# Splitting of the first FFN weight chunks into high and low parts, and the point where the early layer norms wait for them

A Trainium2 kernel in raw Bass, reviewed for correctness before it was run.

## The reference

~~~python
import numpy as np
import jax
import jax.numpy as jnp
def _softmax(x, axis=-1):
    return jax.nn.softmax(x, axis=axis)
def _gelu(x):
    return jax.nn.gelu(x, approximate=True)
def _silu(x):
    return jax.nn.silu(x)
def _sigmoid(x):
    return jax.nn.sigmoid(x)
def _layernorm(x, axis=-1, eps=1e-05):
    m = jnp.mean(x, axis=axis, keepdims=True)
    v = jnp.var(x, axis=axis, keepdims=True)
    return (x - m) / jnp.sqrt(v + eps)
def _scatter_add(tgt, idx, src, axis=0):
    return tgt.at[idx].add(src)
def _segment_sum(src, seg, n):
    return jax.ops.segment_sum(src, seg, n)
kernel_name = 'mk_macaron_d1_jaxref_r4_faade3'
def setup_inputs(seed: int=0):
    np.random.seed(seed)
    _w = jnp.asarray
    def _L0_attn_setup():
        import jax, jax.numpy as jnp
        import numpy as np
        B, S, H = (16, 128, 512)
        NH, NKV = (16, 4)
        HD = H // NH
        def _rope_tables(seq_len, dim, dtype):
            inv_freq = 1.0 / 10000.0 ** (jnp.arange(0, dim, 2, dtype=jnp.float32) / dim)
            t = jnp.arange(seq_len, dtype=jnp.float32)
            freqs = jnp.einsum('i,j->ij', t, inv_freq)
            emb = jnp.concatenate([freqs, freqs], axis=-1)
            cos = jnp.cos(emb)[None, None].astype(dtype)
            sin = jnp.sin(emb)[None, None].astype(dtype)
            return (cos, sin)
        def _rotate_half(x):
            x1, x2 = jnp.split(x, 2, axis=-1)
            return jnp.concatenate([-x2, x1], axis=-1)
        key = jax.random.key(seed)
        kx, kq, kk, kv, ko = jax.random.split(key, 5)
        x = jax.random.normal(kx, (B, S, H), dtype=jnp.float32)
        s = 0.02
        Wq = jax.random.normal(kq, (H, H), dtype=jnp.float32) * s
        Wk = jax.random.normal(kk, (NKV * HD, H), dtype=jnp.float32) * s
        Wv = jax.random.normal(kv, (NKV * HD, H), dtype=jnp.float32) * s
        Wo = jax.random.normal(ko, (H, H), dtype=jnp.float32) * s
        return {'x': x, 'Wq': Wq, 'Wk': Wk, 'Wv': Wv, 'Wo': Wo}
    _L0_attn_in = _L0_attn_setup()
    def _L0_ffn_setup():
        import jax, jax.numpy as jnp
        import numpy as np
        D = 512
        F = 352
        E = 8
        TOPK = 2
        N_SHARED = 2
        ROUTE_SCALE = 1.0
        def _swiglu(x, w1, w2, w3):
            return jax.nn.silu(x @ w1) * (x @ w3) @ w2
        key = jax.random.key(seed)
        ks = jax.random.split(key, 8)
        s = 0.02
        x = jax.random.normal(ks[0], (2, 256, D), dtype=jnp.float32)
        gate_w = jax.random.normal(ks[1], (D, E), dtype=jnp.float32) * s
        Fs = F * N_SHARED
        sw1 = jax.random.normal(ks[2], (D, Fs), dtype=jnp.float32) * s
        sw2 = jax.random.normal(ks[3], (Fs, D), dtype=jnp.float32) * s
        sw3 = jax.random.normal(ks[4], (D, Fs), dtype=jnp.float32) * s
        rw1 = jax.random.normal(ks[5], (E, D, F), dtype=jnp.float32) * s
        rw2 = jax.random.normal(ks[6], (E, F, D), dtype=jnp.float32) * s
        rw3 = jax.random.normal(ks[7], (E, D, F), dtype=jnp.float32) * s
        return {'x': x, 'gate_w': gate_w, 'sw1': sw1, 'sw2': sw2, 'sw3': sw3, 'rw1': rw1, 'rw2': rw2, 'rw3': rw3}
    _L0_ffn_in = _L0_ffn_setup()
    _d = {'L0_attn_x': _L0_attn_in['x'], 'L0_attn_Wq': _L0_attn_in['Wq'], 'L0_attn_Wk': _L0_attn_in['Wk'], 'L0_attn_Wv': _L0_attn_in['Wv'], 'L0_attn_Wo': _L0_attn_in['Wo'], 'L0_ffn_gate_w': _L0_ffn_in['gate_w'], 'L0_ffn_sw1': _L0_ffn_in['sw1'], 'L0_ffn_sw2': _L0_ffn_in['sw2'], 'L0_ffn_sw3': _L0_ffn_in['sw3'], 'L0_ffn_rw1': _L0_ffn_in['rw1'], 'L0_ffn_rw2': _L0_ffn_in['rw2'], 'L0_ffn_rw3': _L0_ffn_in['rw3']}
    _x0 = _d['L0_attn_x']
    _d['L0_attn_x'] = jax.random.normal(jax.random.fold_in(jax.random.key(seed), 1), (2, 1024, 512), dtype=_x0.dtype)
    del _x0
    return _d
def reference(L0_attn_x, L0_attn_Wq, L0_attn_Wk, L0_attn_Wv, L0_attn_Wo, L0_ffn_gate_w, L0_ffn_sw1, L0_ffn_sw2, L0_ffn_sw3, L0_ffn_rw1, L0_ffn_rw2, L0_ffn_rw3):
    def _L0_attn_ref(x, Wq, Wk, Wv, Wo):
        import jax, jax.numpy as jnp
        import numpy as np
        B, S, H = (16, 128, 512)
        NH, NKV = (16, 4)
        HD = H // NH
        def _rope_tables(seq_len, dim, dtype):
            inv_freq = 1.0 / 10000.0 ** (jnp.arange(0, dim, 2, dtype=jnp.float32) / dim)
            t = jnp.arange(seq_len, dtype=jnp.float32)
            freqs = jnp.einsum('i,j->ij', t, inv_freq)
            emb = jnp.concatenate([freqs, freqs], axis=-1)
            cos = jnp.cos(emb)[None, None].astype(dtype)
            sin = jnp.sin(emb)[None, None].astype(dtype)
            return (cos, sin)
        def _rotate_half(x):
            x1, x2 = jnp.split(x, 2, axis=-1)
            return jnp.concatenate([-x2, x1], axis=-1)
        b, s, _ = x.shape
        scaling = HD ** (-0.5)
        q = jnp.einsum('bsh,oh->bso', x, Wq).reshape(b, s, NH, HD).transpose(0, 2, 1, 3)
        k = jnp.einsum('bsh,oh->bso', x, Wk).reshape(b, s, NKV, HD).transpose(0, 2, 1, 3)
        v = jnp.einsum('bsh,oh->bso', x, Wv).reshape(b, s, NKV, HD).transpose(0, 2, 1, 3)
        cos, sin = _rope_tables(s, HD, x.dtype)
        q = q * cos + _rotate_half(q) * sin
        k = k * cos + _rotate_half(k) * sin
        rep = NH // NKV
        k = jnp.repeat(k, rep, axis=1)
        v = jnp.repeat(v, rep, axis=1)
        scores = jnp.einsum('bhqd,bhkd->bhqk', q, k) * scaling
        attn = jax.nn.softmax(scores, axis=-1)
        out = jnp.einsum('bhqk,bhkd->bhqd', attn, v)
        out = out.transpose(0, 2, 1, 3).reshape(b, s, H)
        return jnp.einsum('bsh,oh->bso', out, Wo)
    def _L0_ffn_ref(x, gate_w, sw1, sw2, sw3, rw1, rw2, rw3):
        import jax, jax.numpy as jnp
        import numpy as np
        D = 512
        F = 352
        E = 8
        TOPK = 2
        N_SHARED = 2
        ROUTE_SCALE = 1.0
        def _swiglu(x, w1, w2, w3):
            return jax.nn.silu(x @ w1) * (x @ w3) @ w2
        B, T, _ = x.shape
        xf = x.reshape(-1, D)
        N = xf.shape[0]
        y = _swiglu(xf, sw1, sw2, sw3)
        scores = jax.nn.softmax(xf @ gate_w, axis=-1)
        weights, indices = jax.lax.top_k(scores, TOPK)
        weights = weights * ROUTE_SCALE
        cw = jnp.zeros((N, E), dtype=xf.dtype).at[jnp.arange(N)[:, None], indices].add(weights)
        for e in range(E):
            h = _swiglu(xf, rw1[e], rw2[e], rw3[e])
            y = y + cw[:, e:e + 1] * h
        return y.reshape(B, T, D)
    x = L0_attn_x
    x = x + 0.5 * _L0_ffn_ref(_layernorm(x, axis=-1), L0_ffn_gate_w, L0_ffn_sw1, L0_ffn_sw2, L0_ffn_sw3, L0_ffn_rw1, L0_ffn_rw2, L0_ffn_rw3)
    x = x + _L0_attn_ref(_layernorm(x, axis=-1), L0_attn_Wq, L0_attn_Wk, L0_attn_Wv, L0_attn_Wo)
    x = x + 0.5 * _L0_ffn_ref(_layernorm(x, axis=-1), L0_ffn_gate_w, L0_ffn_sw1, L0_ffn_sw2, L0_ffn_sw3, L0_ffn_rw1, L0_ffn_rw2, L0_ffn_rw3)
    return x
_drawn_inputs = setup_inputs
def setup_inputs(seed=0):
    import zlib
    import numpy as np
    out = dict(_drawn_inputs(seed))
    spreads = {}
    factors = {'L0_attn_Wq': 8.0,
     'L0_attn_Wk': 8.0,
     'L0_attn_Wv': 8.0,
     'L0_attn_Wo': 8.0,
     'L0_ffn_gate_w': 5.597,
     'L0_ffn_rw1': 4.945,
     'L0_ffn_rw2': 4.833,
     'L0_ffn_rw3': 4.848}
    for name, (base, spread) in spreads.items():
        noise = np.random.default_rng([zlib.crc32(name.encode()), seed]).standard_normal(out[name].shape)
        drawn = base * np.exp(spread * noise) if base else spread * noise
        out[name] = jnp.asarray(drawn.astype(out[name].dtype))
    for name, factor in factors.items():
        out[name] = (out[name] * factor).astype(out[name].dtype)
    return out
~~~

## The kernel before

This version passed the check below.

~~~python
import numpy as np
import concourse.bass as bass
from concourse import mybir
P = 128
B, S, D = 2, 1024, 512
TOK = B * S
NT = TOK // P
DC = D // P
GRP = 512
NG = TOK // GRP
TPG = GRP // P
F, E, N_SHARED = 352, 8, 2
FS = F * N_SHARED
HID = FS + E * F
NCH = -(-HID // P)
SUPER = 4
NSUP = NCH // SUPER
SHARED_ONLY = FS // P
WCOL = 2 * D + D
NH, NKV = 16, 4
HD = D // NH
REP = NH // NKV
QT = S // P
SCALE = float(HD) ** -0.5
EPS = 1e-5
RSQRT_BITS = float(0x5F3759DF)
STK = 3 * HD
ROWS = STK + 2
VCOL = 2 * HD + 1
RING = 5
PBUF = 4
LAG = 4
F32 = mybir.dt.float32
F32R = mybir.dt.float32r
BF16 = mybir.dt.bfloat16
I32 = mybir.dt.int32
ALU = mybir.AluOpType
ACT = mybir.ActivationFunctionType
AX = mybir.AxisListType
def ACTIVATION(e, *args, **kw):
    return e.activation(*args, **kw)
def BN_AGGR(e, *args, **kw):
    return e.bn_aggr(*args, **kw)
def BN_STATS(e, *args, **kw):
    return e.bn_stats(*args, **kw)
def MATCH_REPLACE(e, *args, **kw):
    return e.match_replace(*args, **kw)
def MATMUL(e, *args, **kw):
    return e.matmul(*args, **kw)
def MAX(e, *args, **kw):
    return e.max(*args, **kw)
def MEMSET(e, *args, **kw):
    return e.memset(*args, **kw)
def RECIPROCAL(e, *args, **kw):
    return e.reciprocal(*args, **kw)
def SCALAR_TENSOR_TENSOR(e, *args, **kw):
    return e.scalar_tensor_tensor(*args, **kw)
def TENSOR_COPY(e, *args, **kw):
    return e.tensor_copy(*args, **kw)
def TENSOR_REDUCE(e, *args, **kw):
    return e.tensor_reduce(*args, **kw)
def TENSOR_SCALAR(e, *args, **kw):
    return e.tensor_scalar(*args, **kw)
def TENSOR_TENSOR(e, *args, **kw):
    return e.tensor_tensor(*args, **kw)
def TRANSPOSE(e, *args, **kw):
    return e.transpose(*args, **kw)
class Queue:
    def __init__(self, nc, ctx, name):
        self.sem = ctx.enter_context(nc.semaphore(f"{name}_done"))
        self.todo, self.count, self.seen = [], 0, {}
    def do(self, instruction, *args, tick=True, **kw):
        if tick:
            self.count += 1
            self.todo.append(lambda e: instruction(e, *args, **kw).then_inc(self.sem, 1))
        else:
            self.todo.append(lambda e: instruction(e, *args, **kw))
        return (self.sem, self.count) if tick else None
    def wait(self, *events):
        for event in events:
            if event is None:
                continue
            sem, value = event
            if self.seen.get(id(sem), 0) < value:
                self.seen[id(sem)] = value
                self.todo.append(lambda e, s=sem, v=value: e.wait_ge(s, v))
    def last(self):
        return (self.sem, self.count)
    def emit(self, engine):
        for step in self.todo:
            step(engine)
class Landing:
    def __init__(self, nc, ctx, name):
        self.sem, self.count = ctx.enter_context(nc.semaphore(name)), 0
    def start(self, queue, out, in_):
        self.count += 16
        queue.todo.append(lambda e: e.dma_start(out, in_).then_inc(self.sem, 16))
        return (self.sem, self.count)
def macaron(nc, ctx, x, ffn_w, gate_w, wqkv, wo, sel, rope, ident, comb, out):
    def place(name, shape, dt, at):
        at = -(-at // 32) * 32
        end = at + int(np.prod(shape[1:])) * (2 if dt == BF16 else 4)
        assert end <= nc.sbuf_usable_end, (name, end - nc.sbuf_usable_end)
        return nc.alloc_sbuf_tensor_at(name, list(shape), dt, offset=at), end
    QKV = D + 2 * NKV * HD
    x_at = -(-nc.sbuf_base // 64) * 64
    X, at = place("X", (P, NT, D), F32, x_at)
    identf, at = place("identf", (P, P), F32, at)
    identb, at = place("identb", (P, P), BF16, at)
    combS, at = place("combS", (VCOL, HD + 1), F32, at)
    mv, at = place("mv", (P, NT, 2), F32, at)
    stats, at = place("stats", (P, 2, 6), F32, at)
    rstd, at = place("rstd", (P, NT), F32, at)
    ve, at = place("ve", (P, NT), F32, at)
    nwt, at = place("nwt", (P, NT), F32, at)
    xt_at = -(-at // 32) * 32
    xTh, at = place("xTh", (P, B, DC, S), F32R, xt_at)
    xTl, at = place("xTl", (P, B, DC, S), F32R, at)
    xn_at = at
    xn, at = place("xn", (P, 2, D), F32, at)
    arena = at
    first_raw = [place(f"raw{k}", (P, WCOL), F32, xt_at + (DC * S * (1 + 2 * (k // 2)) + WCOL * (k % 2)) * 4)[0]
                 for k in range(RING - 1)]
    assert 2 * WCOL <= DC * S
    raw, at = place("raw", (P, WCOL), F32, arena)
    W, at = place("W", (P, RING, 2, WCOL), F32R, at)
    silu, at = place("silu", (P, 2, GRP), F32, at)
    hid, at = place("hid", (P, 2, GRP), F32, at)
    hidh, at = place("hidh", (P, 2, GRP), F32R, at)
    hidl, at = place("hidl", (P, 2, GRP), F32R, at)
    selS, at = place("selS", (P, NCH * P), BF16, at)
    cwT, at = place("cwT", (P, TOK), BF16, at)
    gf, at = place("gf", (P, DC, E), F32, at)
    gw, at = place("gw", (P, DC, VCOL), F32R, at)
    LT, at = place("LT", (P, GRP), F32, at)
    l16, at = place("l16", (P, NT, 2 * E), F32, at)
    r16, at = place("r16", (P, NT, 2 * E), F32, at)
    m8, at = place("m8", (P, NT, 8), F32, at)
    rmx, at = place("rmx", (P, NT), F32, at)
    rsm, at = place("rsm", (P, NT), F32, at)
    cw, at = place("cw", (P, NT, E), F32, at)
    cwb, at = place("cwb", (P, NT, P), BF16, at)
    KS, at = place("KS", (P, B, NKV, S), F32R, arena)
    V, at = place("V", (P, NT, NKV, VCOL), F32R, at)
    Wqkv, at = place("Wqkv", (P, 2, DC, QKV), F32R, at)
    qtok, at = place("qtok", (P, NT, D), F32, at)
    qtok_at = at - NT * D * 4
    OT, _ = place("OT", (P, GRP), F32, at)
    ropeS, _ = place("ropeS", (P, QT, 2, HD), F32, at)
    SPARE = 1
    wraw, at = place("wraw", (P, DC, QKV), F32, arena + WCOL * 4 * (1 + 2 * SPARE))
    assert at <= arena + WCOL * 4 * (1 + 2 * (SPARE + 1)) and at <= arena + B * NKV * S * 4
    qka, at = place("qka", (P, 2, NH + NKV, HD), F32, x_at)
    qkr, at = place("qkr", (P, 2, NH + NKV, HD), F32, at)
    kst, at = place("kst", (P, 2, NKV, STK), F32, at)
    assert at <= x_at + 2 * TPG * D * 4
    Ph, at = place("Ph", (P, PBUF, 2 * GRP), F32R, x_at)
    Pl, at = place("Pl", (P, PBUF, 2 * GRP), F32R, at)
    assert at <= x_at + NT * D * 4
    TS, at = place("TS", (P, 2, REP, STK), F32, xn_at)
    nmf, at = place("nmf", (P, 3 * REP, QT), F32, at)
    assert at <= arena
    quarter = DC * S * 4
    QS = [place(f"QS{i}", (P, REP, S), F32R, xt_at + quarter * (0, 2, 1)[i])[0] for i in range(3)]
    PT, at = place("PT", (P, 3, 2 * GRP), F32, xt_at + 3 * quarter)
    nm, at = place("nm", (P, 3 * REP, 2 * QT), F32, at)
    MT, at = place("MT", (2 * QT, 2, P), F32, at)
    rL, at = place("rL", (P, 2, TPG), F32, at)
    assert at <= xn_at
    Wo, at = place("Wo", (P, 2, DC, D), F32R, arena + WCOL * 4 * (1 + 2 * (RING - 1)))
    woraw, at = place("woraw", (P, D), F32, at)
    assert at <= qtok_at
    PS = ctx.enter_context(nc.psum_tensor("PS", [P, 8, GRP], F32))
    x_home = nc.dram_tensor("x_home", (TOK, D), F32, kind="Internal").ap()
    pe, act, dve, pool, sp = (Queue(nc, ctx, n) for n in ("pe", "act", "dve", "pool", "sp"))
    in_id, in_comb, in_gate, in_sel, in_rope = (Landing(nc, ctx, n) for n in
                                                ("in_id", "in_comb", "in_gate", "in_sel", "in_rope"))
    in_raw = Landing(nc, ctx, "in_raw")
    in_first = [Landing(nc, ctx, f"in_first{k}") for k in range(RING - 1)]
    in_wqkv = [Landing(nc, ctx, f"in_wqkv{c}") for c in range(DC)]
    in_wo = Landing(nc, ctx, "in_wo")
    in_x = [Landing(nc, ctx, f"in_x{g}") for g in range(NG)]
    in_m = [Landing(nc, ctx, f"in_m{i}") for i in range(3 * REP)]
    out_home = [Landing(nc, ctx, f"out_home{g}") for g in range(NG)]
    out_x = [Landing(nc, ctx, f"out_x{g}") for g in range(NG)]
    bank_free = [None] * 8
    def mm3(dst, lh, ll, rh, rl, first, last):
        pe.do(MATMUL, dst, lh, rh, start=first, stop=False, tick=False)
        pe.do(MATMUL, dst, lh, rl, start=False, stop=False, tick=False)
        return pe.do(MATMUL, dst, ll, rh, start=False, stop=last, tick=last)
    def group_rows(dram, g):
        return dram[g * GRP:(g + 1) * GRP, :].rearrange("(t p) d -> p t d", p=P)
    def group_of_X(g):
        return X[:, g * TPG:(g + 1) * TPG, :]
    def tile_columns(t):
        return t // QT, slice((t % QT) * P, (t % QT + 1) * P)
    id_in = in_id.start(sp, identf[:], ident)
    X_ready = [in_x[g].start(sp, group_of_X(g), group_rows(x, g)) if g < NG // 2 else None for g in range(NG)]
    dve.wait(id_in)
    identb_ready = dve.do(TENSOR_COPY, identb[:], identf[:])
    def to_columns(t, src, src_ready, bank):
        b, cols = tile_columns(t)
        pe.wait(src_ready, bank_free[bank], id_in)
        for c in range(DC):
            turned = pe.do(TRANSPOSE, PS[:, bank, c * P:(c + 1) * P], src[:, c * P:(c + 1) * P], identf[:],
                           tick=(c == DC - 1))
        tile = PS[:, bank, :].rearrange("p (c n) -> p c n", c=DC)
        act.wait(turned)
        hi = act.do(ACTIVATION, xTh[:, b, :, cols], tile, ACT.Copy)
        dve.wait(turned, hi)
        lo = dve.do(TENSOR_TENSOR, xTl[:, b, :, cols], tile, xTh[:, b, :, cols], ALU.subtract)
        bank_free[bank] = lo
        return turned, lo
    xn_free = [None, None]
    def layer_norm(g, ready, banks):
        ts = slice(g * TPG, (g + 1) * TPG)
        tiles = range(g * TPG, (g + 1) * TPG)
        dve.wait(X_ready[g])
        st = [None, None]
        for t in tiles:
            if t == tiles[TPG // 2]:
                yield
            st[t % 2] = dve.do(BN_STATS, stats[:, t % 2, :], X[:, t, :])
            dve.wait(st[t % 2])
            done = dve.do(BN_AGGR, mv[:, t, :], stats[:, t % 2, :])
        dve.wait(done)
        r = dve.do(TENSOR_SCALAR, ve[:, ts], mv[:, ts, 1], EPS, None, ALU.add)
        dve.wait(r)
        r = dve.do(TENSOR_SCALAR, rstd[:, ts].bitcast(I32), ve[:, ts].bitcast(I32), -0.5, RSQRT_BITS,
                   ALU.mult, ALU.add)
        for step in range(4):
            if step == 2:
                yield
            for p, q in ((rstd, rstd), (nwt, ve)):
                dve.wait(r)
                r = dve.do(TENSOR_TENSOR, nwt[:, ts], p[:, ts], q[:, ts], ALU.mult)
            dve.wait(r)
            r = dve.do(TENSOR_SCALAR, nwt[:, ts], nwt[:, ts], -0.5, 1.5, ALU.mult, ALU.add)
            dve.wait(r)
            r = dve.do(TENSOR_TENSOR, rstd[:, ts], rstd[:, ts], nwt[:, ts], ALU.mult)
        dve.wait(r)
        waiting = None
        for t in tiles:
            dve.wait(xn_free[t % 2])
            n = dve.do(TENSOR_SCALAR, xn[:, t % 2, :], X[:, t, :], mv[:, t, 0:1], rstd[:, t:t + 1],
                       ALU.subtract, ALU.mult)
            if waiting:
                yield
                xn_free[waiting[0] % 2], _ = to_columns(*waiting, banks[waiting[0] % len(banks)])
            waiting = (t, xn[:, t % 2, :], n)
        yield
        xn_free[t % 2], ready[g] = to_columns(*waiting, banks[t % len(banks)])
    def finish(steps):
        for _ in steps:
            pass
    def ffn(x_ready, norm, arena_free, first_slot, landing, slot_left, after_group, beside):
        w_ready, w_free, raw_free = [None] * NCH, [None] * RING, [None]
        def slot(k):
            return (first_slot + k) % RING
        def weights(k):
            buffer, land = landing[k] if landing and k < RING - 1 else (raw, in_raw)
            if buffer is raw:
                sp.wait(raw_free[0])
            got = land.start(sp, buffer[:], ffn_w[k])
            s = slot(k)
            pool.wait(got, w_free[s])
            hi = pool.do(TENSOR_COPY, W[:, s, 0, :], buffer[:])
            pool.wait(hi)
            w_ready[k] = pool.do(TENSOR_TENSOR, W[:, s, 1, :], buffer[:], W[:, s, 0, :], ALU.subtract)
            if buffer is raw:
                raw_free[0] = w_ready[k]
        for k in range(RING - 1):
            weights(k)
        yield
        sp.wait(*arena_free())
        pool.wait(*arena_free())
        got_gate = in_gate.start(sp, gf[:], gate_w)
        got_sel = in_sel.start(sp, selS[:], sel)
        weights(RING - 1)
        pool.wait(got_gate)
        z = pool.do(MEMSET, gw[:].bitcast(F32), 0.0)
        pool.wait(z)
        hi = pool.do(TENSOR_COPY, gw[:, :, 0:E], gf[:])
        pool.wait(hi)
        gate_ready = pool.do(TENSOR_TENSOR, gw[:, :, HD + 1:HD + 1 + E], gf[:], gw[:, :, 0:E], ALU.subtract)
        pad_ready = pool.do(MEMSET, l16[:], -1.0)
        z = pool.do(MEMSET, cwb[:], 0.0)
        pool.wait(z)
        ones_ready = pool.do(MEMSET, cwb[:, :, 3 * E:3 * E + 1], 1.0)
        cw_ready, lt_free = [None] * NG, [None]
        BG = 7
        def router(g):
            ts, gb, gs = slice(g * TPG, (g + 1) * TPG), g * GRP // S, slice(g * GRP % S, g * GRP % S + GRP)
            pe.wait(gate_ready, x_ready[g], bank_free[BG])
            for d in range(DC):
                for part in (xTh, xTl):
                    r = pe.do(MATMUL, PS[0:VCOL, BG, :], gw[:, d, :], part[:, gb, d, gs],
                              start=(d == 0 and part is xTh), stop=(d == DC - 1 and part is xTl))
            act.wait(r, lt_free[0])
            bank_free[BG] = r = act.do(ACTIVATION, LT[0:VCOL, :], PS[0:VCOL, BG, :], ACT.Copy)
            yield
            pe.wait(r, comb_in)
            for j in range(TPG):
                r = pe.do(MATMUL, PS[:, BG, j * E:(j + 1) * E], LT[0:VCOL, j * P:(j + 1) * P], combS[:, 0:E],
                          start=True, stop=True)
            lt_free[0] = r
            lg = PS[:, BG, 0:TPG * E].rearrange("p (t e) -> p t e", e=E)
            dve.wait(r)
            r = dve.do(TENSOR_REDUCE, rmx[:, ts], lg, AX.X, ALU.max)
            dve.wait(r, pad_ready)
            r = dve.do(TENSOR_TENSOR, l16[:, ts, 0:E], lg, rmx[:, ts].unsqueeze(2).broadcast_to([P, TPG, E]),
                       ALU.subtract)
            bank_free[BG] = r
            act.wait(r)
            r = act.do(ACTIVATION, l16[:, ts, 0:E], l16[:, ts, 0:E], ACT.Exp)
            yield
            dve.wait(r)
            r = dve.do(TENSOR_REDUCE, rsm[:, ts], l16[:, ts, 0:E], AX.X, ALU.add)
            dve.wait(r)
            dve.do(RECIPROCAL, rsm[:, ts], rsm[:, ts])
            for t in range(g * TPG, (g + 1) * TPG):
                r = dve.do(MAX, m8[:, t, :], l16[:, t, :])
            dve.wait(r)
            r = dve.do(MEMSET, m8[:, ts, 2:8], -1.0)
            dve.wait(r)
            for t in range(g * TPG, (g + 1) * TPG):
                r = dve.do(MATCH_REPLACE, r16[:, t, :], m8[:, t, :], l16[:, t, :], 0.0)
            yield
            dve.wait(r)
            r = dve.do(TENSOR_TENSOR, cw[:, ts], l16[:, ts, 0:E], r16[:, ts, 0:E], ALU.subtract)
            dve.wait(r)
            r = dve.do(TENSOR_TENSOR, cw[:, ts], cw[:, ts], rsm[:, ts].unsqueeze(2).broadcast_to([P, TPG, E]), ALU.mult)
            dve.wait(ones_ready)
            for part in range(3):
                dve.wait(r)
                dst = cwb[:, ts, part * E:(part + 1) * E]
                r = dve.do(TENSOR_COPY, dst, cw[:, ts])
                if part < 2:
                    dve.wait(r)
                    r = dve.do(TENSOR_TENSOR, cw[:, ts], cw[:, ts], dst, ALU.subtract)
            yield
            turned = PS[:, BG, 0:GRP // 2].bitcast(BF16)
            pe.wait(r, identb_ready, bank_free[BG])
            for j in range(TPG):
                r = pe.do(TRANSPOSE, turned[:, j * P:(j + 1) * P], cwb[:, g * TPG + j, :], identb[:])
            dve.wait(r)
            cw_ready[g] = bank_free[BG] = dve.do(TENSOR_COPY, cwT[:, g * GRP:(g + 1) * GRP], turned)
        silu_free, hid_free = [None] * 2, [None] * 2
        Y_free = [bank_free[j] for j in range(TPG)]
        BANK_A, BANK_B, BANK_M = 4, 5, 6
        def second(item):
            k, c, g, s, i, ready = item
            pe.wait(ready)
            first, last = c == 0, c == SUPER - 1
            w2h, w2l = W[:, s, 0, 2 * D:], W[:, s, 1, 2 * D:]
            for j in range(TPG):
                if first:
                    pe.wait(Y_free[j])
                dst, js = PS[:, j, :], slice(j * P, (j + 1) * P)
                pe.do(MATMUL, dst, hidh[:, i, js], w2h, start=first, stop=False, tick=False)
                pe.do(MATMUL, dst, hidh[:, i, js], w2l, start=False, stop=False, tick=False)
                done = pe.do(MATMUL, dst, hidl[:, i, js], w2h, start=False, stop=last)
                if last:
                    t = g * TPG + j
                    dve.wait(done)
                    Y_free[j] = X_ready[g] = dve.do(SCALAR_TENSOR_TENSOR, X[:, t, :], dst, 0.5, X[:, t, :],
                                                    ALU.mult, ALU.add)
            hid_free[i] = done
            if last and k == NCH - 1:
                after_group(g, beside)
            if g == NG - 1:
                w_free[s] = done
                if k + RING < NCH:
                    weights(k + RING)
                if k + RING == NCH:
                    slot_left(done)
        def advance():
            if beside and next(beside[0], "end") == "end":
                beside.pop(0)
        pending, step = [], 0
        for sup in range(NSUP):
            for g in range(NG):
                gb, gs = g * GRP // S, slice(g * GRP % S, g * GRP % S + GRP)
                if sup == 0 and g == 0:
                    if landing:
                        act.wait(w_ready[RING - 2])
                        dve.wait(w_ready[RING - 2])
                    beside += [norm(n) for n in (1, 2) if x_ready[n] is None] + [router(0)]
                    beside += [norm(3)] + [router(n) for n in range(1, NG)]
                while x_ready[g] is None:
                    advance()
                for c in range(SUPER):
                    k = sup * SUPER + c
                    s, i = slot(k), step % 2
                    step += 1
                    routed = k >= SHARED_ONLY
                    while routed and cw_ready[g] is None:
                        advance()
                    pe.wait(w_ready[k], x_ready[g])
                    for bank, col in ((BANK_A, 0), (BANK_B, D)):
                        pe.wait(bank_free[bank])
                        for d in range(DC):
                            ws = slice(col + d * P, col + (d + 1) * P)
                            done = mm3(PS[:, bank, :], W[:, s, 0, ws], W[:, s, 1, ws],
                                       xTh[:, gb, d, gs], xTl[:, gb, d, gs], d == 0, d == DC - 1)
                        if bank == BANK_A:
                            a_done = done
                    b_done = done
                    advance()
                    if routed:
                        pe.wait(cw_ready[g], got_sel, bank_free[BANK_M])
                        m_done = pe.do(MATMUL, PS[:, BANK_M, :], selS[:, k * P:(k + 1) * P],
                                       cwT[:, g * GRP:(g + 1) * GRP], start=True, stop=True)
                    act.wait(a_done, silu_free[i])
                    sl = bank_free[BANK_A] = act.do(ACTIVATION, silu[:, i, :], PS[:, BANK_A, :], ACT.Silu)
                    dve.wait(sl, b_done, hid_free[i])
                    h = dve.do(TENSOR_TENSOR, hid[:, i, :], silu[:, i, :], PS[:, BANK_B, :], ALU.mult)
                    bank_free[BANK_B] = silu_free[i] = h
                    if routed:
                        dve.wait(h, m_done)
                        h = bank_free[BANK_M] = dve.do(TENSOR_TENSOR, hid[:, i, :], hid[:, i, :],
                                                       PS[:, BANK_M, :], ALU.mult)
                    dve.wait(h)
                    h = dve.do(TENSOR_COPY, hidh[:, i, :], hid[:, i, :])
                    dve.wait(h)
                    h = dve.do(TENSOR_TENSOR, hidl[:, i, :], hid[:, i, :], hidh[:, i, :], ALU.subtract)
                    pending.append((k, c, g, s, i, h))
                    if len(pending) > 1:
                        second(pending.pop(0))
                    advance()
        second(pending.pop(0))
        for j in range(TPG):
            bank_free[j] = Y_free[j]
    def attention(h_ready, home, wqkv_in, rope_in, beside):
        ends = [q.last() for q in (pe, act, dve, pool)]
        for q in (pe, act, dve, pool, sp):
            q.wait(*ends)
        w_ready = []
        for c in range(DC):
            act.wait(wqkv_in[c])
            hi = act.do(ACTIVATION, Wqkv[:, 0, c, :], wraw[:, c, :], ACT.Copy)
            dve.wait(hi, wqkv_in[c])
            w_ready.append(dve.do(TENSOR_TENSOR, Wqkv[:, 1, c, :], wraw[:, c, :], Wqkv[:, 0, c, :], ALU.subtract))
        vones = pool.do(MEMSET, V[:, :, :, HD:HD + 1].bitcast(F32), 1.0)
        pool.wait(vones, w_ready[-1])
        ones = pool.do(MEMSET, KS[STK:ROWS, :, :, :].bitcast(F32), 1.0)
        for q in (act, dve, pool):
            q.wait(*home[:NG // 2])
        half = HD // 2
        NQK = NH + NKV
        kst_free, qk_free = [None, None], [None, None]
        k_hi, k_dup, queries = {}, {}, {}
        def rotary(t, src, h0, h1, done):
            i, nh = t % 2, h1 - h0
            qk = src[:, 0:nh * HD].rearrange("p (h d) -> p h d", d=HD)
            cos = ropeS[:, t % QT, 0:1, :].broadcast_to([P, nh, HD])
            sin = ropeS[:, t % QT, 1:2, :].broadcast_to([P, nh, HD])
            dve.wait(done, rope_in, qk_free[i])
            dve.do(TENSOR_TENSOR, qkr[:, i, h0:h1, 0:half], qk[:, :, half:], sin[:, :, 0:half], ALU.mult)
            dve.do(TENSOR_TENSOR, qkr[:, i, h0:h1, half:], qk[:, :, 0:half], sin[:, :, half:], ALU.mult)
            return dve.do(TENSOR_TENSOR, qka[:, i, h0:h1, :], qk, cos, ALU.mult)
        def keys_and_values(t, bq, done):
            i = t % 2
            v = PS[:, bq + 1, NKV * HD:2 * NKV * HD].rearrange("p (h d) -> p h d", d=HD)
            act.wait(done, ones)
            v_hi = act.do(ACTIVATION, V[:, t, :, 0:HD], v, ACT.Copy)
            products = rotary(t, PS[:, bq + 1, :], NH, NH + NKV, v_hi)
            bank_free[bq + 1] = dve.do(TENSOR_TENSOR, V[:, t, :, HD + 1:], v, V[:, t, :, 0:HD], ALU.subtract)
            dve.wait(products)
            k = dve.do(TENSOR_TENSOR, qka[:, i, NH:, :], qka[:, i, NH:, :], qkr[:, i, NH:, :], ALU.add)
            act.wait(k, kst_free[i])
            k_hi[t] = act.do(ACTIVATION, kst[:, i, :, 0:HD].bitcast(F32R), qka[:, i, NH:, :], ACT.Copy)
            pool.wait(k_hi[t])
            k_dup[t] = pool.do(TENSOR_COPY, kst[:, i, :, HD:2 * HD], kst[:, i, :, 0:HD])
        def project(t, bq):
            b, cols = tile_columns(t)
            pe.wait(h_ready[t // TPG], bank_free[bq], bank_free[bq + 1])
            for part, n0, n1 in ((1, D, QKV), (0, 0, D)):
                for c in range(DC):
                    if part == 0 and c == 0:
                        keys_and_values(t, bq, done)
                    if c == DC // 2 or part == 0 and c == 0:
                        yield
                    pe.wait(w_ready[c])
                    done = mm3(PS[:, bq + part, 0:n1 - n0], xTh[:, b, c, cols], xTl[:, b, c, cols],
                               Wqkv[:, 0, c, n0:n1], Wqkv[:, 1, c, n0:n1], c == 0, c == DC - 1)
            products = rotary(t, PS[:, bq, :], 0, NH, done)
            bank_free[bq] = products
            i = t % 2
            pool.wait(products)
            queries[t] = qk_free[i] = pool.do(TENSOR_TENSOR, qtok[:, t, :].rearrange("p (h d) -> p h d", d=HD),
                                              qka[:, i, 0:NH, :], qkr[:, i, 0:NH, :], ALU.add)
        def split_keys(t):
            i = t % 2
            dve.wait(k_hi[t])
            return t, dve.do(TENSOR_TENSOR, kst[:, i, :, 2 * HD:].bitcast(F32R), qka[:, i, NH:, :],
                             kst[:, i, :, 0:HD], ALU.subtract)
        def turn_keys(t, ready):
            b, cols = tile_columns(t)
            bk = 6
            pe.wait(ready, k_dup[t], bank_free[bk])
            for h in range(NKV):
                tr = pe.do(TRANSPOSE, PS[0:STK, bk, h * P:(h + 1) * P], kst[:, t % 2, h, :], identf[:],
                           tick=(h == NKV - 1))
            kst_free[t % 2] = tr
            act.wait(tr)
            keys_ready[b] = bank_free[bk] = act.do(ACTIVATION, KS[0:STK, b, :, cols],
                                                   PS[0:STK, bk, :].rearrange("p (h n) -> p h n", n=P), ACT.Copy)
        keys_ready = [None, None]
        groups = [(b, g) for b in range(B) for g in range(NKV)]
        MISC, OB = 7, 6
        ts_free, mt_free = [None, None], [None, None]
        q_ready, m_ready = {}, {}
        pair_free, pairs, turn, stacks = {}, [], [0], [0]
        def stack_queries(n, t):
            b, g = groups[n]
            tile, i = b * QT + t, stacks[0] % 2
            stacks[0] += 1
            src = qtok[:, tile, g * REP * HD:(g + 1) * REP * HD].rearrange("p (h d) -> p h d", d=HD)
            (hi, op, extra), copy = ((act, ACTIVATION, (ACT.Copy,)), pool) if n < 2 else ((dve, TENSOR_COPY, ()), dve)
            hi.wait(queries[tile], ts_free[i])
            r = hi.do(op, TS[:, i, :, 0:HD].bitcast(F32R), src, *extra)
            copy.wait(r)
            dup = copy.do(TENSOR_COPY, TS[:, i, :, 2 * HD:], TS[:, i, :, 0:HD])
            dve.wait(r)
            r = dve.do(TENSOR_TENSOR, TS[:, i, :, HD:2 * HD].bitcast(F32R), src, TS[:, i, :, 0:HD], ALU.subtract)
            return n, t, i, dup, r
        def turn_queries(n, t, i, *ready):
            pe.wait(*ready, bank_free[MISC])
            for h in range(REP):
                tr = pe.do(TRANSPOSE, PS[0:STK, MISC, h * P:(h + 1) * P], TS[:, i, h, :], identf[:],
                           tick=(h == REP - 1))
            ts_free[i] = tr
            act.wait(tr)
            q_ready[(n, t)] = bank_free[MISC] = act.do(
                ACTIVATION, QS[n % 3][0:STK, :, t * P:(t + 1) * P],
                PS[0:STK, MISC, :].rearrange("p (h n) -> p h n", n=P), ACT.Copy)
        def take_pair():
            i = pairs[turn[0] % len(pairs)]
            turn[0] += 1
            pe.wait(pair_free.get(i))
            return i
        def row_max(n, h, t):
            b, g = groups[n]
            s = (n % 3) * REP + h
            i = take_pair()
            pe.wait(q_ready[(n, t)], keys_ready[b])
            for hf in range(2):
                done = pe.do(MATMUL, PS[:, i + hf, :], QS[n % 3][0:STK, h, t * P:(t + 1) * P],
                             KS[0:STK, b, g, hf * GRP:(hf + 1) * GRP], start=True, stop=True, tick=(hf == 1))
            dve.wait(done)
            pair_free[i] = dve.do(TENSOR_REDUCE, nmf[:, s, t:t + 1], PS[:, i:i + 2, :].rearrange("p b n -> p (b n)"),
                                  AX.X, ALU.max, negate=True)
        def split_max(n, h):
            s = (n % 3) * REP + h
            dve.wait(dve.last())
            hi = dve.do(TENSOR_COPY, nm[:, s, 0:QT].bitcast(F32R), nmf[:, s, :])
            dve.wait(hi)
            return n, h, dve.do(TENSOR_TENSOR, nm[:, s, QT:].bitcast(F32R), nmf[:, s, :], nm[:, s, 0:QT], ALU.subtract)
        def place_max(n, h, ready):
            s, j = (n % 3) * REP + h, h % 2
            pe.wait(ready, bank_free[MISC])
            tr = pe.do(TRANSPOSE, PS[0:2 * QT, MISC, 0:P], nm[:, s, :], identf[:])
            act.wait(tr, mt_free[j])
            bank_free[MISC] = r = act.do(ACTIVATION, MT[:, j, :], PS[0:2 * QT, MISC, 0:P], ACT.Copy)
            sp.wait(r)
            for part in range(2):
                m_ready[(n, h)] = mt_free[j] = in_m[s].start(
                    sp, QS[n % 3][STK + part:STK + part + 1, h, :].bitcast(F32).rearrange("p (t n) -> p t n", n=P),
                    MT[part * QT:(part + 1) * QT, j, :])
        pt_free, p_free, ot_free, rl_free = [None] * 3, [None] * PBUF, [None], [0]
        def scores(n, h, hf, pair, u):
            b, g = groups[n]
            i = take_pair()
            pe.wait(m_ready[(n, h)])
            for j in range(2):
                kt = 2 * pair + j
                done = pe.do(MATMUL, PS[:, i + j, :], KS[0:ROWS, b, g, kt * P:(kt + 1) * P],
                             QS[n % 3][0:ROWS, h, hf * GRP:(hf + 1) * GRP], start=True, stop=True, tick=(j == 1))
            act.wait(done, pt_free[u % 3])
            pair_free[i] = act.do(ACTIVATION, PT[:, u % 3, :], PS[:, i:i + 2, :].rearrange("p b n -> p (b n)"),
                                  ACT.Exp, scale=SCALE)
            return dict(n=n, h=h, hf=hf, pair=pair, u=u, ready=pair_free[i])
        def split_hi(w):
            u = w["u"]
            q, op, extra = (dve, TENSOR_COPY, ()) if hi_on_vector(w) else (act, ACTIVATION, (ACT.Copy,))
            q.wait(w["ready"], p_free[u % PBUF])
            w["ready"] = q.do(op, Ph[:, u % PBUF, :], PT[:, u % 3, :], *extra)
        def split_lo(w):
            u = w["u"]
            q = dve if lo_on_vector(w) else pool
            q.wait(w["ready"], p_free[u % PBUF])
            w["ready"] = pt_free[u % 3] = q.do(TENSOR_TENSOR, Pl[:, u % PBUF, :], PT[:, u % 3, :],
                                               Ph[:, u % PBUF, :], ALU.subtract)
        def hi_on_vector(w):
            return w["u"] % 4 == 1 or w["n"] == len(groups) - 1 and w["u"] % 4 == 3
        def lo_on_vector(w):
            return w["u"] % 4 == 2 or w["n"] == len(groups) - 1 and w["u"] % 4 != 0
        def values(w):
            n, h, hf, pair, u = (w[k] for k in ("n", "h", "hf", "pair", "u"))
            b, g = groups[n]
            pe.wait(w["ready"])
            if pair == 0:
                pe.wait(bank_free[OB])
            for j in range(2):
                kt = 2 * pair + j
                for k, part in enumerate((Ph, Pl)):
                    done = pe.do(MATMUL, PS[0:VCOL, OB, :], V[:, b * QT + kt, g, :],
                                 part[:, u % PBUF, j * GRP:(j + 1) * GRP],
                                 start=(kt == 0 and k == 0), stop=(kt == QT - 1 and k == 1), tick=(k == 1))
            p_free[u % PBUF] = done
            if pair == QT // 2 - 1:
                act.wait(done, ot_free[0])
                bank_free[OB] = r = act.do(ACTIVATION, OT[0:VCOL, :], PS[0:VCOL, OB, :], ACT.Copy)
                outputs.append((n, h, hf, r))
        def store_head(n, h, hf, r):
            b, g = groups[n]
            pe.wait(r, bank_free[MISC], comb_in)
            C = HD + 1
            for j in range(TPG):
                tr = pe.do(MATMUL, PS[:, MISC, j * C:(j + 1) * C], OT[0:VCOL, j * P:(j + 1) * P], combS[:],
                           start=True, stop=True, tick=(j == TPG - 1))
            ot_free[0] = tr
            o = PS[:, MISC, 0:TPG * C].rearrange("p (j w) -> p j w", w=C)
            q = rl_free[0] % 2
            rl_free[0] += 1
            dve.wait(tr)
            r = dve.do(RECIPROCAL, rL[:, q, :], o[:, :, HD])
            dve.wait(r)
            t0, c0 = b * QT + hf * TPG, (g * REP + h) * HD
            bank_free[MISC] = dve.do(TENSOR_TENSOR, qtok[:, t0:t0 + TPG, c0:c0 + HD], o[:, :, 0:HD],
                                     rL[:, q, :].unsqueeze(2).broadcast_to([P, TPG, HD]), ALU.mult)
        stacked = []
        for t in range(NT):
            for _ in range(2):
                if beside and next(beside[0], "end") == "end":
                    beside.pop(0)
            assert not beside or t < QT - 1
            tq = t - QT
            if tq == 0:
                pairs[:] = [4]
                pe.wait(bank_free[4], bank_free[5])
            if tq >= 0:
                turn_queries(*stacked.pop(0))
            steps = project(t, (t % 2) * 2)
            next(steps)
            if t > 0:
                turn_keys(*keys)
            if tq >= 0:
                turn_queries(*stacked.pop(0))
            for h in range(REP - 1):
                if tq >= 0:
                    row_max(0, h, tq)
                if h == 1:
                    keys = split_keys(t)
                    if 0 <= tq + 1 < QT:
                        stacked += [stack_queries(n, tq + 1) for n in range(2)]
                next(steps, None)
            if tq >= 0:
                row_max(0, REP - 1, tq)
        turn_keys(*keys)
        for h in range(REP):
            place_max(*split_max(0, h))
        pairs[:] = [0, 2, 4]
        pe.wait(*bank_free[0:4])
        for q in (act, dve, pool):
            q.wait(queries[NT - 1], *home, dve.last())
        wo_ready = []
        def load_wo(c):
            sp.wait(*w_used, *wo_ready[-1:])
            got = in_wo.start(sp, woraw[:], wo[:, c, :])
            pool.wait(got)
            hi = pool.do(TENSOR_COPY, Wo[:, 0, c, :], woraw[:])
            pool.wait(hi)
            wo_ready.append(pool.do(TENSOR_TENSOR, Wo[:, 1, c, :], woraw[:], Wo[:, 0, c, :], ALU.subtract))
        w_used = (pe.last(),)
        pool.wait(*w_used)
        work, outputs, maxima = [], [], []
        u = 0
        for n in range(len(groups)):
            for un in range(2 * REP * (QT // 2)):
                h, hf, pair = un // QT, un // (QT // 2) % 2, un % (QT // 2)
                if work:
                    split_hi(work[-1])
                    if not lo_on_vector(work[-1]):
                        split_lo(work[-1])
                work.append(scores(n, h, hf, pair, u))
                if n + 1 < len(groups):
                    row_max(n + 1, un // QT, un % QT)
                if maxima:
                    place_max(*maxima.pop(0))
                if n + 1 < len(groups) and un % QT == QT - 1:
                    maxima.append(split_max(n + 1, un // QT))
                if len(work) > 1 and lo_on_vector(work[-2]):
                    split_lo(work[-2])
                if work[0]["u"] == u - LAG:
                    values(work.pop(0))
                if outputs and pair == 0:
                    store_head(*outputs.pop(0))
                if stacked:
                    turn_queries(*stacked.pop(0))
                if n + 2 < len(groups) and un % 4 == 2:
                    stacked.append(stack_queries(n + 2, un // 4))
                if n == len(groups) - 1 and un % QT == 0:
                    load_wo(un // QT)
                u += 1
            if maxima:
                place_max(*maxima.pop(0))
        split_hi(work[-1])
        for w in work[-2:]:
            if lo_on_vector(w) or w is work[-1]:
                split_lo(w)
        store_head(*outputs.pop(0))
        for w in work:
            values(w)
        store_head(*outputs.pop(0))
        for i in (0, 2, 4):
            bank_free[i] = bank_free[i + 1] = pair_free[i]
        return wo_ready
    def project_out(loaded, w_ready, beside):
        heads_ready = dve.last()
        turned = []
        for t in range(NT + 2):
            if t < NT:
                turned.append((t, to_columns(t, qtok[:, t, :], heads_ready, 4 + t % 4)[1]))
            if len(turned) > 2 or t >= NT:
                tt, ready = turned.pop(0)
                b, cols = tile_columns(tt)
                bk, g = tt % 4, tt // TPG
                pe.wait(ready, bank_free[bk])
                for c in range(DC):
                    pe.wait(w_ready[c])
                    done = mm3(PS[:, bk, :], xTh[:, b, c, cols], xTl[:, b, c, cols], Wo[:, 0, c, :], Wo[:, 1, c, :],
                               c == 0, c == DC - 1)
                dve.wait(done, loaded[g])
                bank_free[bk] = X_ready[g] = dve.do(TENSOR_TENSOR, X[:, tt, :], PS[:, bk, :], X[:, tt, :], ALU.add)
                if beside and next(beside[0], "end") == "end":
                    beside.pop(0)
                if tt % TPG == TPG - 1:
                    yield g
    x1_ready, h_ready, x3_ready = [None] * NG, [None] * NG, [None] * NG
    home = [None] * NG
    def to_attention(g, beside):
        sp.wait(X_ready[g])
        home[g] = out_home[g].start(sp, group_rows(x_home, g), group_of_X(g))
        beside.append(layer_norm(g, h_ready, [7]))
    beside, wqkv_in = [], []
    def load_wqkv(slot_free):
        sp.wait(slot_free)
        wqkv_in[:] = [in_wqkv[c].start(sp, wraw[:, c, :], wqkv[:, c, :]) for c in range(DC)]
    first_ffn = ffn(x1_ready, lambda g: layer_norm(g, x1_ready, [7]), lambda: (), (SPARE - NCH) % RING,
                    list(zip(first_raw, in_first)), load_wqkv, to_attention, beside)
    next(first_ffn)
    for g in range(NG // 2, NG):
        X_ready[g] = in_x[g].start(sp, group_of_X(g), group_rows(x, g))
    comb_in = in_comb.start(sp, combS[:], comb)
    rope_in = in_rope.start(sp, ropeS[:], rope)
    finish(layer_norm(0, x1_ready, [4, 5, 6, 7]))
    finish(first_ffn)
    wo_ready = attention(h_ready, home, wqkv_in, rope_in, beside)
    loop_done = [q.last() for q in (pe, act, dve, pool)]
    for q in (act, pool, sp, dve, pe):
        q.wait(*loop_done)
    loaded = [in_x[g].start(sp, group_of_X(g), group_rows(x_home, g)) for g in range(NG)]
    beside = []
    projecting = project_out(loaded, wo_ready, beside)
    def to_output(g, beside):
        sp.wait(X_ready[g])
        out_x[g].start(sp, group_rows(out, g), group_of_X(g))
    second_ffn = ffn(x3_ready, lambda g: layer_norm(g, x3_ready, [7]), lambda: (pe.last(),), 0, None,
                     lambda slot_free: None, to_output, [])
    for g in projecting:
        if g == 0:
            next(second_ffn)
        if g < 2:
            beside.append(layer_norm(g, x3_ready, [4, 5, 6, 7]))
    while beside:
        finish(beside.pop(0))
    finish(second_ffn)
    for o in out_x:
        sp.wait((o.sem, o.count))
    block = ctx.enter_context(nc.Block())
    @block.sync
    def _(e):
        sp.emit(e)
    @block.tensor
    def _(e):
        pe.emit(e)
    @block.scalar
    def _(e):
        act.emit(e)
    @block.vector
    def _(e):
        dve.emit(e)
    @block.gpsimd
    def _(e):
        pool.emit(e)
def shape_constants():
    ident = np.eye(P, dtype=np.float32)
    sel = np.zeros((P, NCH * P), np.float32)
    for e in range(E):
        for part in range(3):
            sel[part * E + e, FS + e * F:FS + (e + 1) * F] = 1.0
    sel[3 * E, :FS] = 1.0
    inv = (1.0 / np.float32(10000.0) ** (np.arange(0, HD, 2, dtype=np.float32) / np.float32(HD))).astype(np.float32)
    ang = np.arange(S, dtype=np.float32)[:, None] * inv[None, :]
    cos = np.cos(ang).astype(np.float32)
    sin = np.sin(ang).astype(np.float32)
    rope = np.stack([np.concatenate([cos, cos], 1), np.concatenate([-sin, sin], 1)], 1)
    rope = np.ascontiguousarray(rope.reshape(QT, P, 2, HD).transpose(1, 0, 2, 3))
    comb = np.zeros((VCOL, HD + 1), np.float32)
    comb[:HD + 1] = np.eye(HD + 1)
    comb[HD + 1:, :HD] = np.eye(HD)
    return ident, sel, rope, comb
def kernel(**inputs):
    from contextlib import ExitStack
    import ml_dtypes
    import concourse.bacc as bacc
    from concourse.bass_utils import run_bass_kernel_spmd
    a = {k: np.asarray(v) for k, v in inputs.items()}
    w1 = np.concatenate([a["L0_ffn_sw1"], a["L0_ffn_rw1"].transpose(1, 0, 2).reshape(D, E * F)], axis=1)
    w3 = np.concatenate([a["L0_ffn_sw3"], a["L0_ffn_rw3"].transpose(1, 0, 2).reshape(D, E * F)], axis=1)
    w2 = np.concatenate([a["L0_ffn_sw2"], a["L0_ffn_rw2"].reshape(E * F, D)], axis=0)
    pad = NCH * P - HID
    def columns(w):
        w = np.pad(w, ((0, 0), (0, pad)))
        return w.reshape(DC, P, NCH, P).transpose(2, 1, 0, 3).reshape(NCH, P, D)
    ffn_w = np.concatenate([columns(w1), columns(w3), np.pad(w2, ((0, pad), (0, 0))).reshape(NCH, P, D)], axis=2)
    def rows(w):
        return w.reshape(DC, P, -1).transpose(1, 0, 2)
    ident, sel, rope, comb = shape_constants()
    arrays = {
        "x": a["L0_attn_x"].reshape(TOK, D),
        "ffn_w": ffn_w,
        "gate_w": rows(a["L0_ffn_gate_w"]),
        "wqkv": rows(np.concatenate([a["L0_attn_Wq"], a["L0_attn_Wk"], a["L0_attn_Wv"]], axis=0).T),
        "wo": rows(a["L0_attn_Wo"].T),
        "sel": sel.astype(ml_dtypes.bfloat16),
        "rope": rope,
        "ident": ident,
        "comb": comb,
    }
    arrays = {k: np.ascontiguousarray(v) for k, v in arrays.items()}
    nc = bacc.Bacc("TRN2", target_bir_lowering=False, num_devices=1)
    args = {k: nc.dram_tensor(k, v.shape, mybir.dt.from_np(v.dtype), kind="ExternalInput").ap()
            for k, v in arrays.items()}
    out = nc.dram_tensor("y", (TOK, D), F32, kind="ExternalOutput").ap()
    with ExitStack() as ctx:
        macaron(nc, ctx, out=out, **args)
    got = run_bass_kernel_spmd(nc, [arrays], core_ids=[0])
    return got.results[0]["y"].reshape(B, S, D)
~~~

## The change

The first four weight chunks of the opening FFN land in buffers borrowed from the second-batch half of the transposed activations. The change gives their high-part copy to ScalarE, so GpSimd only computes the low part and the two engines pipeline across chunks. It also delays the ScalarE and VectorE wait on those chunks until just before the layer norm of group 2, which is the first to overwrite the borrowed space. Group 1's norm and the first FFN steps can then start without waiting for the low parts of all four chunks.

~~~diff
--- before.py
+++ after.py
@@ -262,14 +262,22 @@
             if buffer is raw:
                 sp.wait(raw_free[0])
             got = land.start(sp, buffer[:], ffn_w[k])
             s = slot(k)
-            pool.wait(got, w_free[s])
-            hi = pool.do(TENSOR_COPY, W[:, s, 0, :], buffer[:])
-            pool.wait(hi)
+            if buffer is raw:
+                pool.wait(got, w_free[s])
+                hi = pool.do(TENSOR_COPY, W[:, s, 0, :], buffer[:])
+            else:
+                act.wait(got)
+                hi = act.do(ACTIVATION, W[:, s, 0, :], buffer[:], ACT.Copy)
+            pool.wait(hi, got)
             w_ready[k] = pool.do(TENSOR_TENSOR, W[:, s, 1, :], buffer[:], W[:, s, 0, :], ALU.subtract)
             if buffer is raw:
                 raw_free[0] = w_ready[k]
+        def after_first_weights(steps):
+            act.wait(w_ready[RING - 2])
+            dve.wait(w_ready[RING - 2])
+            yield from steps
         for k in range(RING - 1):
             weights(k)
         yield
         sp.wait(*arena_free())
@@ -381,13 +389,10 @@
         for sup in range(NSUP):
             for g in range(NG):
                 gb, gs = g * GRP // S, slice(g * GRP % S, g * GRP % S + GRP)
                 if sup == 0 and g == 0:
-                    if landing:
-                        act.wait(w_ready[RING - 2])
-                        dve.wait(w_ready[RING - 2])
-                    beside += [norm(n) for n in (1, 2) if x_ready[n] is None] + [router(0)]
-                    beside += [norm(3)] + [router(n) for n in range(1, NG)]
+                    beside += [norm(n) for n in (1,) if x_ready[n] is None] + [after_first_weights(norm(2))]
+                    beside += [router(0), norm(3)] + [router(n) for n in range(1, NG)]
                 while x_ready[g] is None:
                     advance()
                 for c in range(SUPER):
                     k = sup * SUPER + c
~~~

## The check

The check is the build for the chip, then a run in the instruction-level simulator with its race detector on. The run must end, and the outputs must be finite and agree with the reference within bounds. The ways it can end:

A. it passes
B. a data race: two accesses to the same memory (SBUF, PSUM or DRAM) that nothing orders, a PSUM bank conflict among them
C. a semaphore race: a wait that different increments can meet, or an increment or clear that is not ordered with a wait and can change what the wait sees
D. deadlock or hang: instructions wait on each other for ever, whether the build finds the cycle, the simulator stops, or the run times out
E. NaN or inf turns up in an output or on the way
F. wrong values: finite, but they differ from the reference by more than the check allows
G. a read of memory that was never written or still holds another tile's data, or an access out of bounds
H. the build refuses the kernel: no space, an operand or instruction that the hardware rules do not allow, or a check of the builder such as low-precision accumulation
I. the chip stops the program with an error

## The review, before the run

**Borrowed landing buffers against `xTh`/`xTl` (highest risk).** `DC * S` is 4096 floats.
- From `xt_at`, `xTh` batch 0 is 0–4096, `xTh` batch 1 is 4096–8192, `xTl` batch 0 is 8192–12288 and `xTl` batch 1 is 12288–16384.
- `first_raw` starts at 4096, 5632, 12288 and 13824, each 1536 long. The pairs end at 7168 and 15360, so all four lie in batch 1.
- `tile_columns` gives `b = t // QT` with `QT` = 8. Groups 0 and 1 write only batch 0; groups 2 and 3 write only batch 1.
- Running `norm(1)` ahead of the wait is therefore harmless.
- `after_first_weights(norm(2))` queues `act.wait(w_ready[RING - 2])` and the matching `dve.wait` before any instruction of `norm(2)`. `norm(3)` stands later in `beside`, so both batch-1 writers are covered.

**Does `w_ready[3]` cover the new ScalarE reads?** Each GpSimd subtract follows `pool.wait(hi, got)`, so subtract k comes after ScalarE copy k. GpSimd counts in order, so reaching `w_ready[3]` implies all four copies and all four subtracts are done. That protects both the ScalarE writes to `xTh` and the VectorE writes to `xTl`.

**`W` slots.** `first_slot` is (1 − 28) % 5 = 3, so k = 0..3 use slots 3, 4, 0, 1 and k = 4 uses slot 2.
- ScalarE writes part 0 and GpSimd writes part 1 after it. PE waits on `w_ready[k]`, which follows both. `Wqkv` in `attention` uses a like two-engine chain, with VectorE writing part 1.
- ScalarE does not wait on `w_free[s]`, but that is `None` for every k < 5.
- Later chunks use `raw` and keep `pool.wait(got, w_free[s])`. PE's last read of a slot follows the ScalarE write, so the GpSimd rewrite is ordered too.
- `load_wqkv` writes over slot 1 after PE's `done` for k = 23, which is ordered the same way.

**Semaphores.** Each `in_first[k]` carries one DMA, so its value reaches 16 once. Two engines now wait on it, which is harmless. The ScalarE count grows by four, and every later event is taken from the live count. `seen` follows emission order, so no wait is skipped wrongly.

**Deadlock.** Every wait names an event already appended to a queue, so the Python order is itself a legal schedule. ScalarE now stalls on the four DMAs before group 0's columns, but SP issues those DMAs with no wait before them.

**Host-side loops.** The `beside` order is unchanged: norm 1, norm 2, router 0, norm 3, routers 1–3. `while x_ready[g] is None` and the `cw_ready` loop therefore still end.

**Second FFN.** `landing` is `None`, so all chunks take the `raw` path on GpSimd.
- `x3_ready[0]` and `x3_ready[1]` are set by then and `x3_ready[2]` is `None`, so an unconditional `norm(2)` matches the old filter.
- The `if landing` guard has gone, so ScalarE and VectorE also wait on this FFN's `w_ready[3]`. Those GpSimd instructions were queued by `next(second_ffn)` and need nothing later. The cost is a redundant wait.

**Other users of the old wait.** It covered only the GpSimd work of chunks 0–3. `pad_ready`, `ones_ready`, `gate_ready` and `got_sel` keep their own waits. PSUM banks still go through `bank_free`.

**Operands and numerics.** The copy is [128, 1536] FP32 to FP32R with `ACT.Copy`, in SBUF on both sides. The kernel already uses that form for `Wqkv[:, 0, c, :]`. The low part is still taken against the stored high part, so the split keeps its precision. No new tile or uninitialised read appears.

**Least trusted place:** the moved wait, since it must precede every batch-1 write. The byte ranges and the order of `beside` close it.

Chances: A 94%, B 2.5%, C 0.5%, D 1%, E 0.3%, F 0.7%, G 0.4%, H 0.5%, I 0.1%.

Forecast: A

## The result

The version passed the check.

## Which parts matter

Each of these was run through the same check:

- the change without its part at lines 266 to 268 (from `pool.wait(got, w_free[s])`) of the kernel before: passed the check
- the change without its part at lines 385 to 389 (from `if landing:`) of the kernel before: passed the check

## Why

**Borrowed landing buffers.** The sum in `first_raw` uses `DC * S * (1 + 2 * (k // 2)) + WCOL * (k % 2)`, with `DC * S` = 4096 and `WCOL` = 1536. The four buffers start 4096, 5632, 12288 and 13824 floats after `xt_at`, and the pairs end at 7168 and 15360. Batch 1 of `xTh` is 4096–8192 and batch 1 of `xTl` is 12288–16384, so only batch 1 is borrowed.

`tile_columns` returns `t // QT` with `QT` = 8 and each group has four tiles. Groups 0 and 1 therefore write batch 0, and groups 2 and 3 write batch 1. Running `norm(1)` before the wait touches none of the borrowed bytes.

**The moved wait.** `after_first_weights` queues `act.wait(w_ready[RING - 2])` and `dve.wait(w_ready[RING - 2])` before `yield from steps`. Nothing of `norm(2)` enters a queue earlier, and `norm(3)` stands behind it in `beside`. In the printed order this wait is a second guard. `norm(1)` takes seven calls of `advance`, two fall in each step of group 0, and so `norm(2)` starts at the last call of chunk 3's step, after the tensor engine has queued its wait on `w_ready[3]`. Group 2's transposes, and the ScalarE and VectorE writes that wait on them, follow all four chunks by that path too, so wrapping `norm(3)` instead would by the code still be ordered (not run).

**One event covers four chunks and two readers.** `pool.wait(hi, got)` puts each GpSimd subtract after ScalarE's copy of the same chunk. The subtracts run in order on GpSimd, so chunk 3's event implies all eight reads. Without `hi` in that wait, the subtract could read `W[:, s, 0, :]` while ScalarE still writes it (not run). The `got` there looks redundant for data order, since ScalarE already waited on it (not run).

**`W` slots.** The ScalarE path has no wait on `w_free[s]`. It is taken only for `landing and k < RING - 1`, so chunks 0 to 3. With `first_slot` = (1 − 28) % 5 = 3 they fill slots 3, 4, 0 and 1, and chunk 4 fills slot 2: each is a first use, and `w_free` is still `None`. Later chunks keep `pool.wait(got, w_free[s])`. The tensor engine waits on `w_ready[k]`, which follows both parts. Using the ScalarE path for a reused slot without that wait could overwrite weights still being read (not run).

**Second FFN.** `landing` is `None`, so every chunk takes the `raw` path. Groups 0 and 1 are already normalised there and group 2 is not, so the new list queues the same norms in the same order as the old one. The lost `if landing` guard adds a wait on GpSimd work already queued; nothing there waits on a later instruction.

**Numbers.** The low part is still `buffer[:]` minus the stored high part, so the pair is formed as before whichever engine writes the high part. `Wqkv[:, 0, c, :]` already used the same `ACT.Copy` into `F32R`.

**What the runs decide.** The whole change passed. It also passed with the copies left on GpSimd and the wait moved, and with the copies on ScalarE and the wait left early. So each part passes alone, and neither repairs the other. No run removed the wait entirely or moved it later, so the runs do not show that it is needed; by the code the tensor engine's wait on `w_ready[3]` already orders group 2's writes. No timing is shown, so whether the change is faster is not settled.

## On a chip

No chip run is shown, so the pass leaves open the gain in time and whether ScalarE and GpSimd give the same bits in an `F32R` high part on silicon. By the code, any difference in that rounding is carried into the low part, because the subtract reads the stored value. The GPSIMD Engine Reference says an instruction completes only when all eight cores are done, which supports counting on `w_ready[RING - 2]`.

## The review in hindsight

The forecast of A was right. The deciding step was turning the placement formula into ranges and stating that "all four lie in batch 1", then matching that to "Groups 0 and 1 write only batch 0; groups 2 and 3 write only batch 1". That shows why `norm(1)` may run ahead of the wait, and that the batch-1 writers stand behind it. The review named the moved wait as the place to trust least, but did not see that the tensor engine's own wait on `w_ready[3]`, queued before group 2's transposes, already orders those writes.

The second step that mattered was asking whether one GpSimd event also covers the new ScalarE reads. The review closed it with `pool.wait(hi, got)`. It also noticed the missing `w_free[s]` wait on the new path and bounded it by the slot numbers.

One small step is terse: "GpSimd counts in order" is asserted from the engine's order alone. The conclusion holds, and the kernel before relied on the same property when it waited only on chunk 3. No real flaw is found in the rest; the two partial runs agree with its treatment of the copy and the wait as separate questions.

## What to carry to other kernels

When a wait that guards borrowed memory is moved later, compute the byte range of the loan and find the first instruction on each engine that writes into it; check that the wait, or a chain of other waits that follows the last read of the loan, is ordered ahead of that one. When a read of the borrowed buffer moves to another engine, check that the event guarding reuse still follows the new read, here through the subtract that waits on the copy. If the new path drops a slot-free wait, count the trips that take it and confirm each fills a slot for the first time.
